# Multi-head latent attention block followed by an FP4-quantized gated feed-forward

A Trainium2 kernel in raw Bass, and a series of changes to it. Each change is traced through the code, then its result is given.

A setup phase loads the weights, fuses some projections on the tensor engine and quantizes the feed-forward weights to FP4 blocks on the vector engine. A loop over `B` = 8 batches then runs on every engine, each batch holding `NT` = 8 row tiles. For each head the tensor engine writes 16 score tiles, the scalar engine exponentiates them into a four-slot ring `prob`, GpSimd computes the low parts into `prob_lo`, and the tensor engine accumulates the values three steps behind the scores. The vector engine normalizes each half, adds the residual and quantizes the feed-forward activations, and the sync engine stores the result from the two-slot buffer `y`. All cross-engine order comes from counted semaphores; every DMA adds 16 to its semaphore and every compute instruction that signals adds 1.

## The inputs

The reference program's inputs, by name, type and shape:

~~~text
L0_attn_h_t: float32 [8, 1024, 128]
L0_attn_W_DQ: float32 [128, 32]
L0_attn_b_DQ: float32 [32]
L0_attn_W_UQ: float32 [32, 1024]
L0_attn_b_UQ: float32 [1024]
L0_attn_W_DKV: float32 [128, 32]
L0_attn_b_DKV: float32 [32]
L0_attn_W_UK: float32 [32, 1024]
L0_attn_b_UK: float32 [1024]
L0_attn_W_UV: float32 [32, 1024]
L0_attn_b_UV: float32 [1024]
L0_attn_W_QR: float32 [32, 256]
L0_attn_b_QR: float32 [256]
L0_attn_W_KR: float32 [128, 32]
L0_attn_b_KR: float32 [32]
L0_attn_W_O: float32 [1024, 128]
L0_attn_b_O: float32 [128]
L0_ffn_w_gate: float32 [352, 128]
L0_ffn_w_up: float32 [352, 128]
L0_ffn_w_down: float32 [128, 352]
~~~

## The kernel

This version passes the check below.

~~~python
from contextlib import ExitStack
import concourse.bass as bass
from concourse import mybir
F32 = mybir.dt.float32
F32R = mybir.dt.float32r
BF16 = mybir.dt.bfloat16
F16 = mybir.dt.float16
U32 = mybir.dt.uint32
ALU = mybir.AluOpType
ACT = mybir.ActivationFunctionType
AX = mybir.AxisListType
P = 128
LN_EPS = 1e-5
FP4_BLOCK = 16
FP4_MAX = 6.0
FP4_MIN_SCALE = 1e-12
EXPONENT_BITS = 0x7F800000
ROUND_HALF = 1.5 * 2.0 ** 22
TIES_DOWN = 1.0 - 2.0 ** -24
class Chain:
    def __init__(self, sem, per_pass):
        self.sem, self.per_pass = sem, per_pass
    def begin(self, eng, index):
        self.eng, self.base, self.n = eng, index * self.per_pass, 0
    def link(self, ins):
        self.n += 1
        ins.then_inc(self.sem, 1)
        self.eng.wait_ge(self.sem, self.base + self.n)
    def end(self):
        assert self.n == self.per_pass, (self.n, self.per_pass)
def mla_fp4_ffn_kernel(nc, x, W_DQ, b_DQ, W_UQ, b_UQ, W_DKV, b_DKV, W_UK, b_UK, W_UV, b_UV,
                       W_QR, b_QR, W_KR, b_KR, W_O, b_O, w_gate, w_up, w_down, out):
    B, S, D = x.shape
    DC = W_DQ.shape[1]
    DR = W_KR.shape[1]
    H = W_QR.shape[1] // DR
    DK = W_UQ.shape[1] // H
    I = w_gate.shape[0]
    LAT = DC + DR
    NT = S // P
    HALF = 512
    NSTEP = 2 * NT
    CW = 3 * DC + 1
    SCALE = float(DK + DR) ** -0.5
    NRING = 4
    LAG = 3
    IK = [(k, min(P, I - k)) for k in range(0, I, P)]
    NB_X, NB_H = D // FP4_BLOCK, I // FP4_BLOCK
    assert 2 * LAT == P and D == P and DK == P and NT * P == S
    with ExitStack() as ctx:
        def sb(name, shape, dt=F32):
            return ctx.enter_context(nc.sbuf_tensor(name, shape, dt))
        def bank(name):
            return ctx.enter_context(nc.psum_tensor(name, [P, HALF], F32))
        def sem(name):
            return ctx.enter_context(nc.semaphore(name))
        scores_ps = [bank(f"scores_ps{i}") for i in range(2)]
        rowmax_ps = [bank(f"rowmax_ps{i}") for i in range(2)]
        values_ps = [bank(f"values_ps{i}") for i in range(2)]
        miscA, miscB = bank("miscA"), bank("miscB")
        misc = [miscA, miscB]
        ident = sb("ident", [P, P])
        ones_row = sb("ones_row", [1, P])
        minus_half = sb("minus_half", [P, NT])
        wd = sb("wd", [P, 2 * LAT])
        wdq = sb("wdq", [P, DC])
        bias_k = sb("bias_k", [P, 1])
        bias_q = sb("bias_q", [DC, 1])
        wuq = sb("wuq", [DC + 1, H * DK])
        wuk = sb("wuk", [DC, H * DK])
        wuv = sb("wuv", [DC + 1, H * DK])
        wqr = sb("wqr", [DC + 1, H * DR])
        wo = sb("wo", [P, H, D])
        bo_row = sb("bo_row", [1, D])
        bdkv_row = sb("bdkv_row", [1, DC])
        wraw = sb("wraw", [P, 2 * len(IK), P])
        wdown_raw = sb("wdown_raw", [P, I])
        head_t = sb("head_t", [P, 2, 3 * (DC + 1)])
        absorb = sb("absorb", [DC + 1, H, 2 * LAT])
        wvo = sb("wvo", [P, H * DC // P, D])
        bias_row = sb("bias_row", [1, D])
        bias_c = sb("bias_c", [P, DC])
        wq_x = sb("wq_x", [P, 2 * len(IK), P])
        wq_down = sb("wq_down", [P, I])
        wgu_t = sb("wgu_t", [P, 2, I])
        wdown_t = sb("wdown_t", [P, len(IK), D])
        x_in = sb("x_in", [P, NT, D])
        x_keep = sb("x_keep", [P, NT, D])
        stats = sb("stats", [P, NT, 6])
        mean = sb("mean", [P, NT])
        var_eps = sb("var_eps", [P, NT])
        rstd = sb("rstd", [P, NT])
        xn = sb("xn", [P, NT, D])
        xn_t = sb("xn_t", [P, S])
        k_hi2 = sb("k_hi2", [P, S], F32R)
        keys = sb("keys", [P, S], F32R)
        keys_one = sb("keys_one", [LAT + 2, S], F32R)
        cq = sb("cq", [DC + 1, S])
        c_full = sb("c_full", [P, NT, DC])
        c_rest = sb("c_rest", [P, NT, DC])
        cval = sb("cval", [P, NT, CW + 1], BF16)
        q_hi = [sb(f"q_hi{i}", [P, S], F32R) for i in range(2)]
        q_lo = [sb(f"q_lo{i}", [LAT + 2, S], F32R) for i in range(2)]
        tile_max = sb("tile_max", [P, NT, 2])
        row_max = sb("row_max", [P, NT])
        shift_hi = sb("shift_hi", [NT, P], F32R)
        shift_lo = sb("shift_lo", [NT, P], F32R)
        prob = sb("prob", [P, NRING, HALF])
        prob_lo = sb("prob_lo", [P, NRING, HALF], F16)
        prob_hi = prob[:, :, :].bitcast(BF16).rearrange("p r (n two) -> p r n two", two=2)[:, :, :, 1]
        ctx_sum = sb("ctx_sum", [P, 2, 4, DC])
        row_sum_inv = sb("row_sum_inv", [P, 2, 4])
        context = sb("context", [P, NT, H * DC])
        context_t = sb("context_t", [P, H * DC])
        x2 = sb("x2", [P, NT, D])
        stats2 = sb("stats2", [P, NT, 6])
        mean2 = sb("mean2", [P, NT])
        ln_tmp = sb("ln_tmp", [P, 5, NT])
        var_eps2 = sb("var_eps2", [P, NT])
        rstd2 = sb("rstd2", [P, NT])
        x2n = sb("x2n", [P, D])
        xq = sb("xq", [P, D])
        xq_t = sb("xq_t", [P, P])
        tanh_g = sb("tanh_g", [P, I])
        gated = sb("gated", [P, I])
        hidden = sb("hidden", [P, I])
        hq = sb("hq", [P, I])
        hq_t = sb("hq_t", [P, len(IK) * P])
        y = sb("y", [P, 2, D])
        blk_max = sb("blk_max", [P, NB_H])
        blk_scale = sb("blk_scale", [P, NB_H])
        blk_inv = sb("blk_inv", [P, NB_H])
        quant_a = sb("quant_a", [P, I])
        quant_b = sb("quant_b", [P, I])
        x_loaded, w_loaded = sem("x_loaded"), sem("w_loaded")
        out_stored = [sem(f"out_stored{i}") for i in range(2)]
        consts_ready, pool_step = sem("consts_ready"), sem("pool_step")
        setup_pe, setup_act = sem("setup_pe"), sem("setup_act")
        chain_s = Chain(sem("chain_s"), 9 * (2 * len(IK) + 1))
        weights_quantized = sem("weights_quantized")
        x_kept, var_ready, rstd_ready, xn_ready = sem("x_kept"), sem("var_ready"), sem("rstd_ready"), sem("xn_ready")
        xn_transposed, xn_t_ready = sem("xn_transposed"), sem("xn_t_ready")
        k_projected, k_hi_ready, k_lo_ready = sem("k_projected"), sem("k_hi_ready"), sem("k_lo_ready")
        cq_projected, cq_ready = sem("cq_projected"), sem("cq_ready")
        c_projected, c_ready = sem("c_projected"), sem("c_ready")
        chain_a = Chain(sem("chain_a"), 7)
        q_projected, q_hi_ready, q_lo_ready = sem("q_projected"), sem("q_hi_ready"), sem("q_lo_ready")
        probe_ready, probe_reduced = sem("probe_ready"), sem("probe_reduced")
        max_ready, max_transposed = sem("max_ready"), sem("max_transposed")
        shift_ready, shift_loaded = sem("shift_ready"), sem("shift_loaded")
        scores_ready, prob_ready, prob_lo_ready = sem("scores_ready"), sem("prob_ready"), sem("prob_lo_ready")
        prob_used = [sem(f"prob_used{i}") for i in range(NRING)]
        values_used = [sem(f"values_used{i}") for i in range(2)]
        chain_h = Chain(sem("chain_h"), 2)
        context_ready = sem("context_ready")
        ctx_transposed, ctx_t_ready = sem("ctx_transposed"), sem("ctx_t_ready")
        attn_out, x2_ready = sem("attn_out"), sem("x2_ready")
        var2_ready, rstd2_ready = sem("var2_ready"), sem("rstd2_ready")
        xq_ready, xq_transposed, xq_t_ready = sem("xq_ready"), sem("xq_transposed"), sem("xq_t_ready")
        gate_up, tanh_ready, hq_ready = sem("gate_up"), sem("tanh_ready"), sem("hq_ready")
        hq_transposed, hq_t_ready = sem("hq_transposed"), sem("hq_t_ready")
        down, y_ready = sem("down"), sem("y_ready")
        chain_x = Chain(sem("chain_x"), 3)
        chain_f = Chain(sem("chain_f"), 19)
        N_LOADS = 25
        def quantize(dve, chain, dst, src, n):
            rows = src.shape[0]
            nb = n // FP4_BLOCK
            bmax, scale, inv = blk_max[:rows, :nb], blk_scale[:rows, :nb], blk_inv[:rows, :nb]
            a, b = quant_a[:rows, :n], quant_b[:rows, :n]
            def blocks(t):
                return t.rearrange("p (n k) -> p n k", k=FP4_BLOCK)
            def spread(t):
                return t.unsqueeze(2).to_broadcast([rows, nb, FP4_BLOCK])
            chain.link(nc.vector.tensor_reduce(bmax, blocks(src), AX.X, ALU.max, apply_absolute_value=True))
            chain.link(nc.vector.tensor_scalar(scale, bmax, 1.0 / FP4_MAX, FP4_MIN_SCALE, ALU.mult, ALU.max))
            chain.link(nc.vector.reciprocal(inv, scale))
            chain.link(nc.vector.tensor_tensor(blocks(a), blocks(src), spread(inv), ALU.mult))
            chain.link(nc.vector.tensor_scalar(b.bitcast(U32), a.bitcast(U32), EXPONENT_BITS, None, ALU.bitwise_and))
            chain.link(nc.vector.tensor_scalar(b, b, 1.0, ROUND_HALF, ALU.max, ALU.mult))
            chain.link(nc.vector.scalar_tensor_tensor(out=a, in0=a, scalar=TIES_DOWN, in1=b, op0=ALU.mult, op1=ALU.add))
            chain.link(nc.vector.tensor_tensor(a, a, b, ALU.subtract))
            return nc.vector.tensor_tensor(blocks(dst), blocks(a), spread(scale), ALU.mult)
        def aggregate(chain, stats_, mean_, var_eps_):
            total, diff, squares, var, between = (ln_tmp[:, k, :] for k in range(5))
            nc.vector.tensor_tensor(total, stats_[:, :, 1], stats_[:, :, 4], ALU.add)
            nc.vector.tensor_tensor(diff, stats_[:, :, 1], stats_[:, :, 4], ALU.subtract)
            chain.link(nc.vector.tensor_tensor(squares, stats_[:, :, 2], stats_[:, :, 5], ALU.add))
            nc.vector.tensor_scalar(mean_[:, :], total, 0.5, None, ALU.mult)
            nc.vector.tensor_scalar(var, squares, 1.0 / D, LN_EPS, ALU.mult, ALU.add)
            chain.link(nc.vector.scalar_tensor_tensor(out=between, in0=diff, scalar=0.25, in1=diff,
                                                      op0=ALU.mult, op1=ALU.mult))
            return nc.vector.tensor_tensor(var_eps_[:, :], var, between, ALU.add)
        block = ctx.enter_context(nc.Block())
        @block.sync
        def _(sp):
            def load(dst, src):
                sp.dma_start(dst, src).then_inc(w_loaded, 16)
                count[0] += 1
            count = [0]
            sp.dma_start(x_in[:, :, :], x[0].rearrange("(j p) d -> p j d", p=P)).then_inc(x_loaded, 16)
            for r in range(2):
                load(wd[:, r * LAT:r * LAT + DC], W_DKV)
                load(wd[:, r * LAT + DC:(r + 1) * LAT], W_KR)
                load(bias_k[r * LAT:r * LAT + DC, :], b_DKV.rearrange("(p a) -> p a", a=1))
                load(bias_k[r * LAT + DC:(r + 1) * LAT, :], b_KR.rearrange("(p a) -> p a", a=1))
            load(wdq[:, :], W_DQ)
            load(bias_q[:, :], b_DQ.rearrange("(p a) -> p a", a=1))
            load(wuq[0:DC, :], W_UQ)
            load(wuq[DC:DC + 1, :], b_UQ.rearrange("(a n) -> a n", a=1))
            load(wuk[:, :], W_UK)
            load(wuv[0:DC, :], W_UV)
            load(wuv[DC:DC + 1, :], b_UV.rearrange("(a n) -> a n", a=1))
            load(wqr[0:DC, :], W_QR)
            load(wqr[DC:DC + 1, :], b_QR.rearrange("(a n) -> a n", a=1))
            load(wo[:, :, :], W_O.rearrange("(h p) n -> p h n", p=P))
            load(bo_row[:, :], b_O.rearrange("(a n) -> a n", a=1))
            load(bdkv_row[:, :], b_DKV.rearrange("(a n) -> a n", a=1))
            for g, w in enumerate((w_gate, w_up)):
                full = len(IK) - 1
                load(wraw[:, g * len(IK):g * len(IK) + full, :], w[0:full * P, :].rearrange("(t p) n -> p t n", p=P))
                load(wraw[0:IK[-1][1], g * len(IK) + full, :], w[full * P:I, :])
            load(wdown_raw[:, :], w_down)
            assert count[0] == N_LOADS, count
            def batch(b, last):
                for h in range(H):
                    n = b * H + h
                    sp.wait_ge(shift_ready, 2 * (n + 1))
                    sp.dma_start(q_lo[h % 2][LAT:LAT + 1, :].bitcast(F32).rearrange("a (j s) -> a j s", s=P), shift_hi[:, :].bitcast(F32))\
                      .then_inc(shift_loaded, 16)
                    sp.dma_start(q_lo[h % 2][LAT + 1:LAT + 2, :].bitcast(F32).rearrange("a (j s) -> a j s", s=P), shift_lo[:, :].bitcast(F32))\
                      .then_inc(shift_loaded, 16)
                    if h == 0 and not last:
                        sp.wait_ge(xn_ready, b + 1)
                        sp.wait_ge(x_kept, b + 1)
                        sp.dma_start(x_in[:, :, :], x[bass.ds(b + 1, 1), :, :].rearrange("a (j p) d -> p (a j) d", p=P))\
                          .then_inc(x_loaded, 16)
                for j in range(NT):
                    sp.wait_ge(y_ready, b * NT + j + 1)
                    sp.dma_start(out[bass.ds(b, 1), j * P:(j + 1) * P, :].rearrange("a p d -> (a p) d"), y[:, j % 2, :])\
                      .then_inc(out_stored[j % 2], 16)
            with sp.Fori(0, B - 1) as b:
                batch(b, False)
            batch(B - 1, True)
            for r in range(2):
                sp.wait_ge(out_stored[r], 16 * B * NT // 2)
        @block.gpsimd
        def _(pool):
            pool.memset(ident[:, :], 0.0).then_inc(pool_step, 1)
            pool.wait_ge(pool_step, 1)
            pool.affine_select(out=ident[:, :], in_=ident[:, :], compare_op=ALU.not_equal, fill=1.0, base=0,
                               pattern=[[-1, P]], channel_multiplier=1).then_inc(consts_ready, 1)
            with pool.Fori(0, B) as b:
                pool.wait_ge(var_ready, b + 1)
                pool.wait_ge(consts_ready, 6)
                pool.tensor_tensor(rstd[:, :], var_eps[:, :], minus_half[:, :], ALU.pow).then_inc(rstd_ready, 1)
                for h in range(H):
                    n = b * H + h
                    for u in range(NSTEP):
                        r = u % NRING
                        pool.wait_ge(prob_ready, NSTEP * n + u + 1)
                        pool.tensor_tensor(prob_lo[:, r, :], prob[:, r, :], prob_hi[:, r, :], ALU.subtract)\
                            .then_inc(prob_lo_ready, 1)
                pool.wait_ge(var2_ready, b + 1)
                pool.tensor_tensor(rstd2[:, :], var_eps2[:, :], minus_half[:, :], ALU.pow).then_inc(rstd2_ready, 1)
        @block.scalar
        def _(act):
            act.wait_ge(w_loaded, 16 * N_LOADS)
            for r in range(2):
                nc.scalar.mul(absorb[:, :, r * LAT + DC:(r + 1) * LAT], wqr[:, :].rearrange("p (h d) -> p h d", h=H), SCALE)
            for h in range(H):
                act.wait_ge(setup_pe, 2 * h + 1)
                nc.scalar.copy(head_t[:, h % 2, :], miscA[:, 0:3 * (DC + 1)]).then_inc(setup_act, 1)
                act.wait_ge(setup_pe, 2 * h + 2)
                for r in range(2):
                    nc.scalar.mul(absorb[:, h, r * LAT:r * LAT + DC], miscB[0:DC + 1, 0:DC], SCALE).then_inc(setup_act, 1)
                row = h * DC % P
                nc.scalar.copy(wvo[row:row + DC, h * DC // P, :], miscB[0:DC, P:2 * P]).then_inc(setup_act, 1)
            act.wait_ge(setup_pe, 2 * H + 1)
            nc.scalar.copy(bias_row[:, :], scores_ps[0][0:1, 0:D]).then_inc(setup_act, 1)
            nc.scalar.copy(bias_c[:, :], scores_ps[1][:, 0:DC]).then_inc(setup_act, 1)
            act.wait_ge(setup_pe, 2 * H + 2)
            nc.scalar.copy(wgu_t[:, 0, :], miscA[:, 0:I]).then_inc(setup_act, 1)
            nc.scalar.copy(wgu_t[:, 1, :], miscB[:, 0:I]).then_inc(setup_act, 1)
            act.wait_ge(setup_pe, 2 * H + 3)
            for t, (k, m) in enumerate(IK):
                nc.scalar.copy(wdown_t[0:m, t, :], scores_ps[0][0:m, t * P:(t + 1) * P]).then_inc(setup_act, 1)
            def q_high(n, h):
                for half in range(2):
                    cols = slice(half * HALF, (half + 1) * HALF)
                    act.wait_ge(q_projected, 2 * n + half + 1)
                    nc.scalar.copy(q_hi[h % 2][:, cols], misc[half][:, :]).then_inc(q_hi_ready, 1)
            with act.Fori(0, B) as b:
                act.wait_ge(x_loaded, 16 * (b + 1))
                nc.scalar.copy(x_keep[:, :, :], x_in[:, :, :]).then_inc(x_kept, 1)
                for half in range(2):
                    cols = slice(half * HALF, (half + 1) * HALF)
                    act.wait_ge(xn_transposed, 2 * b + half + 1)
                    nc.scalar.copy(xn_t[:, cols], misc[half][:, :]).then_inc(xn_t_ready, 1)
                for half in range(2):
                    cols = slice(half * HALF, (half + 1) * HALF)
                    act.wait_ge(k_projected, 2 * b + half + 1)
                    for rows, dst in ((slice(0, LAT), keys), (slice(0, LAT), keys_one), (slice(LAT, P), k_hi2)):
                        nc.scalar.activation(dst[rows, cols], misc[half][rows, :], ACT.Identity,
                                             bias=bias_k[rows, 0:1]).then_inc(k_hi_ready, 1)
                for half in range(2):
                    cols = slice(half * HALF, (half + 1) * HALF)
                    act.wait_ge(cq_projected, 2 * b + half + 1)
                    nc.scalar.activation(cq[0:DC, cols], misc[half][0:DC, :], ACT.Identity,
                                         bias=bias_q[:, 0:1]).then_inc(cq_ready, 1)
                q_high(b * H, 0)
                q_high(b * H + 1, 1)
                for h in range(H):
                    n = b * H + h
                    for u in range(NSTEP):
                        act.wait_ge(scores_ready, NSTEP * n + u + 1)
                        act.wait_ge(prob_used[u % NRING], NSTEP // NRING * n + u // NRING)
                        nc.scalar.activation(prob[:, u % NRING, :], scores_ps[u % 2][:, :], ACT.Exp).then_inc(prob_ready, 1)
                    if h + 2 < H:
                        q_high(n + 2, h + 2)
                for j in range(NT):
                    act.wait_ge(ctx_transposed, b * NT + j + 1)
                    nc.scalar.copy(context_t[:, :], miscA[:, 0:H * DC]).then_inc(ctx_t_ready, 1)
                for j in range(NT):
                    i = b * NT + j
                    act.wait_ge(xq_transposed, i + 1)
                    nc.scalar.copy(xq_t[:, :], miscA[:, 0:P]).then_inc(xq_t_ready, 1)
                    act.wait_ge(gate_up, i + 1)
                    nc.scalar.activation(tanh_g[:, :], miscB[:, 0:I], ACT.Tanh, scale=0.5).then_inc(tanh_ready, 1)
                    act.wait_ge(hq_transposed, i + 1)
                    for t, (k, m) in enumerate(IK):
                        nc.scalar.copy(hq_t[0:m, t * P:(t + 1) * P], miscA[0:m, t * P:(t + 1) * P]).then_inc(hq_t_ready, 1)
        @block.vector
        def _(dve):
            nc.vector.memset(ones_row[:, :], 1.0).then_inc(consts_ready, 1)
            nc.vector.memset(minus_half[:, :], -0.5).then_inc(consts_ready, 1)
            nc.vector.memset(keys_one[LAT:LAT + 2, :].bitcast(F32), 1.0).then_inc(consts_ready, 1)
            nc.vector.memset(cq[DC:DC + 1, :], 1.0).then_inc(consts_ready, 1)
            nc.vector.memset(cval[:, :, 3 * DC:CW], 1.0).then_inc(consts_ready, 1)
            chain_s.begin(dve, 0)
            dve.wait_ge(w_loaded, 16 * N_LOADS)
            for t in range(2 * len(IK)):
                rows = IK[t % len(IK)][1]
                chain_s.link(quantize(dve, chain_s, wq_x[0:rows, t, :], wraw[0:rows, t, :], D))
            chain_s.link(quantize(dve, chain_s, wq_down[:, :], wdown_raw[:, :], I))
            chain_s.end()
            def q_low(n, h):
                for half in range(2):
                    cols = slice(half * HALF, (half + 1) * HALF)
                    dve.wait_ge(q_hi_ready, 2 * n + half + 1)
                    nc.vector.tensor_tensor(q_lo[h % 2][0:LAT, cols], misc[half][0:LAT, :],
                                            q_hi[h % 2][0:LAT, cols], ALU.subtract).then_inc(q_lo_ready, 1)
            def probe_max(n, k):
                dve.wait_ge(probe_ready, NSTEP * n + k + 1)
                nc.vector.tensor_reduce(tile_max[:, k // 2, k % 2:k % 2 + 1], rowmax_ps[k % 2][:, :], AX.X, ALU.max)\
                    .then_inc(probe_reduced, 1)
            def shift(n):
                dve.wait_ge(probe_reduced, NSTEP * (n + 1))
                nc.vector.tensor_reduce(row_max[:, :], tile_max[:, :, :], AX.X, ALU.max).then_inc(max_ready, 1)
                dve.wait_ge(max_transposed, n + 1)
                nc.vector.tensor_scalar(shift_hi[:, :], miscA[0:NT, 0:P], -1.0, None, ALU.mult).then_inc(shift_ready, 1)
                dve.wait_ge(shift_ready, 2 * n + 1)
                nc.vector.scalar_tensor_tensor(out=shift_lo[:, :], in0=miscA[0:NT, 0:P], scalar=-1.0, in1=shift_hi[:, :],
                                               op0=ALU.mult, op1=ALU.subtract).then_inc(shift_ready, 1)
            def normalize(n, h, half):
                dve.wait_ge(prob_used[NRING - 1], NSTEP // NRING * n + 2 * half + 2)
                acc = values_ps[half][:, 0:4 * CW].rearrange("p (s c) -> p s c", c=CW)
                nc.vector.tensor_reduce(ctx_sum[:, half, :, :], acc[:, :, 0:3 * DC].rearrange("p s (k d) -> p s d k", k=3),
                                        AX.X, ALU.add)
                ins = nc.vector.reciprocal(row_sum_inv[:, half, :], acc[:, :, 3 * DC])
                chain_h.link(ins)
                nc.vector.tensor_tensor(context[:, 4 * half:4 * half + 4, h * DC:(h + 1) * DC], ctx_sum[:, half, :, :],
                                        row_sum_inv[:, half, :].unsqueeze(2).to_broadcast([P, 4, DC]),
                                        ALU.mult).then_inc(values_used[half], 1)
            with dve.Fori(0, B) as b:
                chain_a.begin(dve, b)
                dve.wait_ge(x_loaded, 16 * (b + 1))
                for j in range(NT):
                    ins = nc.vector.bn_stats(stats[:, j, :], x_in[:, j, :])
                chain_a.link(ins)
                aggregate(chain_a, stats, mean, var_eps).then_inc(var_ready, 1)
                dve.wait_ge(rstd_ready, b + 1)
                for j in range(NT):
                    ins = nc.vector.tensor_scalar(xn[:, j, :], x_in[:, j, :], mean[:, j:j + 1], rstd[:, j:j + 1],
                                                  ALU.subtract, ALU.mult)
                ins.then_inc(xn_ready, 1)
                for half in range(2):
                    cols = slice(half * HALF, (half + 1) * HALF)
                    dve.wait_ge(k_hi_ready, 6 * b + 3 * half + 3)
                    nc.vector.scalar_tensor_tensor(out=keys[LAT:P, cols], in0=misc[half][LAT:P, :],
                                                   scalar=bias_k[LAT:P, 0:1], in1=k_hi2[LAT:P, cols],
                                                   op0=ALU.add, op1=ALU.subtract).then_inc(k_lo_ready, 1)
                dve.wait_ge(c_projected, b + 1)
                dve.wait_ge(setup_act, 4 * H + 2)
                cp = miscA[:, 0:NT * DC].rearrange("p (j d) -> p j d", d=DC)
                chain_a.link(nc.vector.tensor_tensor(c_full[:, :, :], cp, bias_c[:, :].unsqueeze(1).to_broadcast([P, NT, DC]),
                                                     ALU.add))
                hi, mid, lo = (cval[:, :, (2 - k) * DC:(3 - k) * DC] for k in range(3))
                chain_a.link(nc.vector.tensor_copy(hi, c_full[:, :, :]))
                chain_a.link(nc.vector.tensor_tensor(c_rest[:, :, :], c_full[:, :, :], hi, ALU.subtract))
                chain_a.link(nc.vector.tensor_copy(mid, c_rest[:, :, :]))
                nc.vector.tensor_tensor(lo, c_rest[:, :, :], mid, ALU.subtract).then_inc(c_ready, 1)
                chain_a.end()
                q_low(b * H, 0)
                q_low(b * H + 1, 1)
                for k in range(NSTEP):
                    probe_max(b * H, k)
                shift(b * H)
                for h in range(H):
                    n = b * H + h
                    chain_h.begin(dve, n)
                    if h + 1 < H:
                        for k in range(NSTEP):
                            probe_max(n + 1, k)
                    normalize(n, h, 0)
                    if h + 1 < H:
                        shift(n + 1)
                    normalize(n, h, 1)
                    if h + 2 < H:
                        q_low(n + 2, h + 2)
                    chain_h.end()
                chain_x.begin(dve, b)
                for j in range(NT):
                    dve.wait_ge(attn_out, b * NT + j + 1)
                    if j == 0:
                        dve.wait_ge(x_kept, b + 1)
                    ins = nc.vector.tensor_tensor(x2[:, j, :], miscB[:, 0:D], x_keep[:, j, :], ALU.add)
                    ins.then_inc(x2_ready, 1)
                    dve.wait_ge(x2_ready, b * NT + j + 1)
                    ins = nc.vector.bn_stats(stats2[:, j, :], x2[:, j, :])
                chain_x.link(ins)
                aggregate(chain_x, stats2, mean2, var_eps2).then_inc(var2_ready, 1)
                dve.wait_ge(rstd2_ready, b + 1)
                chain_x.end()
                for j in range(NT):
                    i = b * NT + j
                    chain_f.begin(dve, i)
                    chain_f.link(nc.vector.tensor_scalar(x2n[:, :], x2[:, j, :], mean2[:, j:j + 1], rstd2[:, j:j + 1],
                                                         ALU.subtract, ALU.mult))
                    quantize(dve, chain_f, xq[:, :], x2n[:, :], D).then_inc(xq_ready, 1)
                    dve.wait_ge(gate_up, i + 1)
                    dve.wait_ge(tanh_ready, i + 1)
                    chain_f.link(nc.vector.scalar_tensor_tensor(out=gated[:, :], in0=tanh_g[:, :], scalar=1.0,
                                                                in1=miscB[:, 0:I], op0=ALU.add, op1=ALU.mult))
                    chain_f.link(nc.vector.scalar_tensor_tensor(out=hidden[:, :], in0=gated[:, :], scalar=0.5,
                                                                in1=miscA[:, 0:I], op0=ALU.mult, op1=ALU.mult))
                    quantize(dve, chain_f, hq[:, :], hidden[:, :], I).then_inc(hq_ready, 1)
                    chain_f.end()
                    dve.wait_ge(down, i + 1)
                    dve.wait_ge(out_stored[j % 2], 16 * (b * (NT // 2) + j // 2))
                    nc.vector.tensor_tensor(y[:, j % 2, :], miscB[:, 0:D], x2[:, j, :], ALU.add).then_inc(y_ready, 1)
        @block.tensor
        def _(pe):
            mm = nc.tensor.matmul
            tr = nc.tensor.transpose
            pe.wait_ge(w_loaded, 16 * N_LOADS)
            pe.wait_ge(consts_ready, 6)
            W = DC + 1
            mm(scores_ps[1][:, 0:DC], ones_row[:, :], bdkv_row[:, :], start=True, stop=True)
            for h in range(H):
                cols = slice(h * DK, (h + 1) * DK)
                if h > 0:
                    pe.wait_ge(setup_act, 4 * h)
                tr(miscA[:, 0:W], wuq[:, cols], ident[0:W, 0:W])
                tr(miscA[:, W:W + DC], wuk[:, cols], ident[0:DC, 0:DC])
                mm(miscA[:, W + DC:2 * W], ones_row[:, :], ones_row[:, 0:1], start=True, stop=True)
                tr(miscA[:, 2 * W:3 * W], wuv[:, cols], ident[0:W, 0:W]).then_inc(setup_pe, 1)
                pe.wait_ge(setup_act, 4 * h + 1)
                ht = head_t[:, h % 2, :]
                mm(miscB[0:W, 0:DC], ht[:, 0:W], ht[:, W:W + DC], start=True, stop=True)
                mm(miscB[0:DC, P:2 * P], ht[:, 2 * W:2 * W + DC], wo[:, h, :], start=True, stop=True)
                mm(scores_ps[0][0:1, 0:D], ht[:, 3 * W - 1:3 * W], wo[:, h, :], start=(h == 0), stop=False)\
                    .then_inc(setup_pe, 1)
            mm(scores_ps[0][0:1, 0:D], ones_row[:, 0:1], bo_row[:, :], start=False, stop=True).then_inc(setup_pe, 1)
            pe.wait_ge(setup_act, 4 * H + 2)
            pe.wait_ge(chain_s.sem, chain_s.per_pass)
            for g in range(2):
                for t, (k, m) in enumerate(IK):
                    last = tr(misc[g][:, k:k + m], wq_x[0:m, g * len(IK) + t, :], ident[0:m, 0:m])
            last.then_inc(setup_pe, 1)
            for t, (k, m) in enumerate(IK):
                last = tr(scores_ps[0][0:m, t * P:(t + 1) * P], wq_down[:, k:k + m], ident[:, :])
            last.then_inc(setup_pe, 1)
            pe.wait_ge(setup_act, 4 * H + 4 + len(IK))
            def q_project(n, h):
                if h == 0:
                    pe.wait_ge(c_ready, b_now[0] + 1)
                    pe.wait_ge(cq_ready, 2 * (b_now[0] + 1))
                else:
                    pe.wait_ge(q_hi_ready, 2 * n)
                    pe.wait_ge(q_lo_ready, 2 * n)
                    if h >= 2:
                        pe.wait_ge(shift_ready, 2 * n)
                for half in range(2):
                    mm(misc[half][:, :], absorb[:, h, :], cq[:, half * HALF:(half + 1) * HALF], start=True, stop=True)\
                        .then_inc(q_projected, 1)
            def probe(n, h, k):
                if k == 0:
                    pe.wait_ge(q_hi_ready, 2 * (n + 1))
                if h > 0 or k >= 2:
                    pe.wait_ge(probe_reduced, NSTEP * n + k - 1)
                j, half = k // 2, k % 2
                mm(rowmax_ps[half][:, :], q_hi[h % 2][:, j * P:(j + 1) * P], keys[:, half * HALF:(half + 1) * HALF],
                   start=True, stop=True).then_inc(probe_ready, 1)
            def shift_turn(n, h):
                pe.wait_ge(max_ready, n + 1)
                done = 2 * (n + 1) if h > 0 else 2 * (n + 2)
                pe.wait_ge(q_hi_ready, done)
                pe.wait_ge(q_lo_ready, done)
                tr(miscA[0:NT, 0:P], row_max[:, :], ident[:, :]).then_inc(max_transposed, 1)
            def score(n, h, u):
                half, t = u // NT, u % NT
                cols = slice(half * HALF, (half + 1) * HALF)
                if u == 0:
                    pe.wait_ge(shift_loaded, 32 * (n + 1))
                    pe.wait_ge(q_lo_ready, 2 * (n + 1))
                if u >= 2:
                    pe.wait_ge(prob_ready, NSTEP * n + u - 1)
                bank_ = scores_ps[u % 2]
                mm(bank_[:, :], keys[:, t * P:(t + 1) * P], q_hi[h % 2][:, cols], start=True, stop=False)
                mm(bank_[:, :], keys_one[:, t * P:(t + 1) * P], q_lo[h % 2][:, cols], start=False, stop=True)\
                    .then_inc(scores_ready, 1)
            def values(n, v):
                half, t, r = v // NT, v % NT, v % NRING
                if t == 0:
                    pe.wait_ge(values_used[half], n)
                pe.wait_ge(prob_ready, NSTEP * n + v + 1)
                pe.wait_ge(prob_lo_ready, NSTEP * n + v + 1)
                for s in range(4):
                    blk = slice(s * P, (s + 1) * P)
                    mm(values_ps[half][:, s * CW:(s + 1) * CW], prob_hi[:, r, blk], cval[:, t, 0:CW],
                       start=(t == 0 and s == 0), stop=False, skip_group_check=True)
                    last = mm(values_ps[half][:, s * CW + DC:(s + 1) * CW], prob_lo[:, r, blk], cval[:, t, DC:CW],
                              start=False, stop=(t == NT - 1), skip_group_check=True)
                last.then_inc(prob_used[r], 1)
            PROBES = [2, 1] * 5 + [1]
            b_now = [None]
            with pe.Fori(0, B) as b:
                b_now[0] = b
                pe.wait_ge(xn_ready, b + 1)
                for j in range(NT):
                    last = tr(misc[j // 4][:, j % 4 * P:(j % 4 + 1) * P], xn[:, j, :], ident[:, :])
                    if j % 4 == 3:
                        last.then_inc(xn_transposed, 1)
                pe.wait_ge(xn_t_ready, 2 * (b + 1))
                for half in range(2):
                    mm(misc[half][:, :], wd[:, :], xn_t[:, half * HALF:(half + 1) * HALF], start=True, stop=True)\
                        .then_inc(k_projected, 1)
                for half in range(2):
                    pe.wait_ge(k_hi_ready, 6 * b + 3 * half + 3)
                    pe.wait_ge(k_lo_ready, 2 * b + half + 1)
                    mm(misc[half][0:DC, :], wdq[:, :], xn_t[:, half * HALF:(half + 1) * HALF], start=True, stop=True)\
                        .then_inc(cq_projected, 1)
                pe.wait_ge(cq_ready, 2 * b + 1)
                for j in range(NT):
                    last = mm(miscA[:, j * DC:(j + 1) * DC], xn_t[:, j * P:(j + 1) * P], wd[:, 0:DC], start=True, stop=True)
                last.then_inc(c_projected, 1)
                q_project(b * H, 0)
                q_project(b * H + 1, 1)
                for k in range(NSTEP):
                    probe(b * H, 0, k)
                shift_turn(b * H, 0)
                for h in range(H):
                    n = b * H + h
                    k = 0
                    for u in range(NSTEP + LAG):
                        if u < NSTEP:
                            score(n, h, u)
                        if h + 1 < H:
                            if u < len(PROBES):
                                for _ in range(PROBES[u]):
                                    probe(n + 1, h + 1, k)
                                    k += 1
                            if u == 13:
                                shift_turn(n + 1, h + 1)
                        if u == NSTEP and h + 2 < H:
                            q_project(n + 2, h + 2)
                        if u >= LAG:
                            values(n, u - LAG)
                for half in range(2):
                    pe.wait_ge(values_used[half], H * (b + 1))
                for j in range(NT):
                    i = b * NT + j
                    if j > 0:
                        pe.wait_ge(x2_ready, i)
                    for k in range(2):
                        last = tr(miscA[:, k * P:(k + 1) * P], context[:, j, k * P:(k + 1) * P], ident[:, :])
                    last.then_inc(ctx_transposed, 1)
                    pe.wait_ge(ctx_t_ready, i + 1)
                    for k in range(2):
                        mm(miscB[:, 0:D], context_t[:, k * P:(k + 1) * P], wvo[:, k, :], start=(k == 0), stop=False)
                    mm(miscB[:, 0:D], ones_row[:, :], bias_row[:, :], start=False, stop=True).then_inc(attn_out, 1)
                for j in range(NT):
                    i = b * NT + j
                    pe.wait_ge(xq_ready, i + 1)
                    tr(miscA[:, 0:P], xq[:, :], ident[:, :]).then_inc(xq_transposed, 1)
                    pe.wait_ge(xq_t_ready, i + 1)
                    mm(miscB[:, 0:I], xq_t[:, :], wgu_t[:, 0, :], start=True, stop=True)
                    mm(miscA[:, 0:I], xq_t[:, :], wgu_t[:, 1, :], start=True, stop=True).then_inc(gate_up, 1)
                    pe.wait_ge(hq_ready, i + 1)
                    for t, (k, m) in enumerate(IK):
                        last = tr(miscA[0:m, t * P:(t + 1) * P], hq[:, k:k + m], ident[:, :])
                    last.then_inc(hq_transposed, 1)
                    pe.wait_ge(hq_t_ready, len(IK) * (i + 1))
                    for t, (k, m) in enumerate(IK):
                        last = mm(miscB[:, 0:D], hq_t[0:m, t * P:(t + 1) * P], wdown_t[0:m, t, :],
                                  start=(t == 0), stop=(t == len(IK) - 1))
                    last.then_inc(down, 1)
                pe.wait_ge(y_ready, NT * (b + 1))
_INS = ['h_t', 'W_DQ', 'b_DQ', 'W_UQ', 'b_UQ', 'W_DKV', 'b_DKV', 'W_UK', 'b_UK', 'W_UV', 'b_UV', 'W_QR', 'b_QR',
        'W_KR', 'b_KR', 'W_O', 'b_O']
_INS = [f'L0_attn_{n}' for n in _INS] + ['L0_ffn_w_gate', 'L0_ffn_w_up', 'L0_ffn_w_down']
_OUTS = [((8, 1024, 128), 'float32')]
def kernel(**inputs):
    import numpy as _np
    import concourse.bacc as _bacc
    from concourse import mybir as _mybir
    from concourse.bass_utils import run_bass_kernel_spmd as _run
    nc = _bacc.Bacc("TRN2", target_bir_lowering=False, num_devices=1)
    arrays, args = {}, []
    for name in _INS:
        a = _np.ascontiguousarray(inputs[name])
        arrays[f"in_{name}_dram"] = a
        args.append(nc.dram_tensor(f"in_{name}_dram", a.shape, _mybir.dt.from_np(a.dtype), kind="ExternalInput").ap())
    for i, (shape, dtype) in enumerate(_OUTS):
        dt = _mybir.dt.from_np(_np.dtype(dtype))
        args.append(nc.dram_tensor(f"out_{i}_dram", shape, dt, kind="ExternalOutput").ap())
    mla_fp4_ffn_kernel(nc, *args)
    r = _run(nc, [arrays], core_ids=[0])
    got = tuple(r.results[0][f"out_{i}_dram"] for i in range(len(_OUTS)))
    return got[0]
~~~

## The check

Each version is built for the chip and then run in the instruction-level simulator with its race detector on. The run must end, and the outputs must be finite and agree with the reference within bounds. A version can fail by a data race (a PSUM bank conflict among them), a semaphore race, a deadlock, NaN or inf, wrong values, a read of memory that it has not written, or a refusal by the build. The simulator fills memory that was never written with NaN and refuses most reads of bytes that still belong to an earlier tile.

## Change 1, to the kernel above

~~~diff
--- before.py
+++ after.py
@@ -162,7 +162,7 @@
         down, y_ready = sem("down"), sem("y_ready")
         chain_x = Chain(sem("chain_x"), 3)
         chain_f = Chain(sem("chain_f"), 19)
-        N_LOADS = 25
+        N_LOADS = 23
         def quantize(dve, chain, dst, src, n):
             rows = src.shape[0]
             nb = n // FP4_BLOCK
@@ -214,8 +214,8 @@
             load(wqr[0:DC, :], W_QR)
             load(wqr[DC:DC + 1, :], b_QR.rearrange("(a n) -> a n", a=1))
             load(wo[:, :, :], W_O.rearrange("(h p) n -> p h n", p=P))
-            load(bo_row[:, :], b_O.rearrange("(a n) -> a n", a=1))
-            load(bdkv_row[:, :], b_DKV.rearrange("(a n) -> a n", a=1))
+            sp.dma_start(bo_row[:, :], b_O.rearrange("(a n) -> a n", a=1)).then_inc(out_stored[0], 16)
+            sp.dma_start(bdkv_row[:, :], b_DKV.rearrange("(a n) -> a n", a=1)).then_inc(out_stored[1], 16)
             for g, w in enumerate((w_gate, w_up)):
                 full = len(IK) - 1
                 load(wraw[:, g * len(IK):g * len(IK) + full, :], w[0:full * P, :].rearrange("(t p) n -> p t n", p=P))
@@ -243,7 +243,7 @@
                 batch(b, False)
             batch(B - 1, True)
             for r in range(2):
-                sp.wait_ge(out_stored[r], 16 * B * NT // 2)
+                sp.wait_ge(out_stored[r], 16 * (B * NT // 2 + 1))
         @block.gpsimd
         def _(pool):
             pool.memset(ident[:, :], 0.0).then_inc(pool_step, 1)
@@ -332,6 +332,8 @@
                         nc.scalar.copy(hq_t[0:m, t * P:(t + 1) * P], miscA[0:m, t * P:(t + 1) * P]).then_inc(hq_t_ready, 1)
         @block.vector
         def _(dve):
+            for half in range(2):
+                nc.vector.memset(row_sum_inv[:, half, :], 1.0).then_inc(values_used[half], 1)
             nc.vector.memset(ones_row[:, :], 1.0).then_inc(consts_ready, 1)
             nc.vector.memset(minus_half[:, :], -0.5).then_inc(consts_ready, 1)
             nc.vector.memset(keys_one[LAT:LAT + 2, :].bitcast(F32), 1.0).then_inc(consts_ready, 1)
@@ -363,7 +365,7 @@
                 nc.vector.scalar_tensor_tensor(out=shift_lo[:, :], in0=miscA[0:NT, 0:P], scalar=-1.0, in1=shift_hi[:, :],
                                                op0=ALU.mult, op1=ALU.subtract).then_inc(shift_ready, 1)
             def normalize(n, h, half):
-                dve.wait_ge(prob_used[NRING - 1], NSTEP // NRING * n + 2 * half + 2)
+                dve.wait_ge(prob_used[NRING - 1], NSTEP // NRING * n + 2 * half + 3)
                 acc = values_ps[half][:, 0:4 * CW].rearrange("p (s c) -> p s c", c=CW)
                 nc.vector.tensor_reduce(ctx_sum[:, half, :, :], acc[:, :, 0:3 * DC].rearrange("p s (k d) -> p s d k", k=3),
                                         AX.X, ALU.add)
@@ -447,7 +449,7 @@
                     quantize(dve, chain_f, hq[:, :], hidden[:, :], I).then_inc(hq_ready, 1)
                     chain_f.end()
                     dve.wait_ge(down, i + 1)
-                    dve.wait_ge(out_stored[j % 2], 16 * (b * (NT // 2) + j // 2))
+                    dve.wait_ge(out_stored[j % 2], 16 * (b * (NT // 2) + j // 2 + 1))
                     nc.vector.tensor_tensor(y[:, j % 2, :], miscB[:, 0:D], x2[:, j, :], ALU.add).then_inc(y_ready, 1)
         @block.tensor
         def _(pe):
@@ -455,6 +457,8 @@
             tr = nc.tensor.transpose
             pe.wait_ge(w_loaded, 16 * N_LOADS)
             pe.wait_ge(consts_ready, 6)
+            for r in range(2):
+                pe.wait_ge(out_stored[r], 16)
             W = DC + 1
             mm(scores_ps[1][:, 0:DC], ones_row[:, :], bdkv_row[:, :], start=True, stop=True)
             for h in range(H):
@@ -474,6 +478,8 @@
             mm(scores_ps[0][0:1, 0:D], ones_row[:, 0:1], bo_row[:, :], start=False, stop=True).then_inc(setup_pe, 1)
             pe.wait_ge(setup_act, 4 * H + 2)
             pe.wait_ge(chain_s.sem, chain_s.per_pass)
+            for r in range(NRING):
+                tr(scores_ps[1][:, 0:P], ident[:, :], ident[:, :]).then_inc(prob_used[r], 1)
             for g in range(2):
                 for t, (k, m) in enumerate(IK):
                     last = tr(misc[g][:, k:k + m], wq_x[0:m, g * len(IK) + t, :], ident[0:m, 0:m])
@@ -523,7 +529,7 @@
             def values(n, v):
                 half, t, r = v // NT, v % NT, v % NRING
                 if t == 0:
-                    pe.wait_ge(values_used[half], n)
+                    pe.wait_ge(values_used[half], n + 1)
                 pe.wait_ge(prob_ready, NSTEP * n + v + 1)
                 pe.wait_ge(prob_lo_ready, NSTEP * n + v + 1)
                 for s in range(4):
@@ -578,7 +584,7 @@
                         if u >= LAG:
                             values(n, u - LAG)
                 for half in range(2):
-                    pe.wait_ge(values_used[half], H * (b + 1))
+                    pe.wait_ge(values_used[half], H * (b + 1) + 1)
                 for j in range(NT):
                     i = b * NT + j
                     if j > 0:
~~~

The change gives `out_stored`, `values_used` and `prob_used` one extra early increment each, moves the `bo_row` and `bdkv_row` loads onto `out_stored`, and raises most waits on these semaphores by one step. Two things are to be checked: whether each wait on `out_stored` and `values_used` still stands for the event it guards, and whether each `Exp` writes its `prob` slot only after `values` has read the slot's earlier contents.

`B` and `NT` are 8. Each `out_stored[r]` gets 16 from one row load, then 16 per store, four stores a batch. The tensor engine awaits 16 on both before any matmul that could lead to a store, so 16 means the row landed. Rewriting `y[:, j % 2, :]` awaits 16 * (4b + j // 2 + 1): the load and every earlier store of that slot. SP ends at 528 = 16 * 33. `values_used[half]` gets one from the `memset` and one per `normalize`, so `n + 1` still names head n-1's normalization, and `H * (b + 1) + 1` the batch's last.

`Exp` at step u still awaits 4n + u // 4 on `prob_used`, which the setup transpose leaves one `values` call short. It also awaits `scores_ready`, incremented by `score(n, h, u)`. With `LAG` = 3, `values(n, u - 4)` is issued one iteration before that score; for u < 4 the reader, if there is one, belongs to the previous head. The Trainium skill, "TensorE: Matmul & The Clock Gate", states that matmuls complete in program order. The slot's reads therefore end first, GpSimd's included, because `values` awaited `prob_lo_ready`.

Verdict: it passes the check.

Result: the version passed the check.

## Change 2, to the kernel above

~~~diff
--- before.py
+++ after.py
@@ -447,7 +447,7 @@
                     quantize(dve, chain_f, hq[:, :], hidden[:, :], I).then_inc(hq_ready, 1)
                     chain_f.end()
                     dve.wait_ge(down, i + 1)
-                    dve.wait_ge(out_stored[j % 2], 16 * (b * (NT // 2) + j // 2))
+                    dve.wait_ge(out_stored[j % 2], 16 * (b * (NT // 2) + j // 2 + 1))
                     nc.vector.tensor_tensor(y[:, j % 2, :], miscB[:, 0:D], x2[:, j, :], ALU.add).then_inc(y_ready, 1)
         @block.tensor
         def _(pe):
~~~

The change raises by 16 the `out_stored[j % 2]` count that the vector engine waits for before it writes `y[:, j % 2, :]`. Two things are to be checked: whether the stores that supply each awaited count can be issued before the `y_ready` increment that follows the wait, and whether `y[:, j % 2, :]` is overwritten only after its previous store has finished reading it.

Each `out_stored` semaphore is incremented only by the stores in `batch`, 16 per store and four stores per batch. The store of tile j stands behind `sp.wait_ge(y_ready, b * NT + j + 1)`. `y_ready` has one source, the `tensor_tensor` into `y[:, j % 2, :]` directly after the changed wait. Before tile j, its semaphore can receive 4b + j // 2 stores, while the wait asks for 4b + j // 2 + 1, so it includes the store of tile j itself.

At b = 0, j = 0 the vector engine awaits `out_stored[0]` at 16 and the count is 0. SP holds tile 0's store until `y_ready` is 1, and that increment follows the vector engine's wait. Neither can move. The tensor engine, done with `down` for tile 0, then stands at `xq_ready` 1 of 2, the scalar engine at `xq_transposed` 1 of 2, and GpSimd at `var_ready` 1 of 2.

The buffer's first rewrite is at j = 2, with a count of 32 that includes tile 0's store. No overwrite could precede a read there, but execution never gets past j = 0.

Verdict: it deadlocks.

Result: the version deadlocked.

~~~text
DeadlockException: Deadlock detected!
simulate(): machine quiescent with 35 timeline(s) still parked — deadlock:
  core 0 I-1746: parked on SemWait { wait: SyncWait { sync_type: semaphore, id: 151, ant_name: Some("xq_transposed"), wait_mode: sem_ge_reg, wait_value: None, wait_reg: Some("Activation_tmp_1017") }, receive_overhead_ns: 8 }
  core 0 I-1748: parked on DeviceAcquire { device: Engine { engine: Activation, component: WAIT_STAGE }, role: OTHER, parts: DeviceParts { mask: 65535, mode: 0 } }
  core 0 I-1750: parked on DeviceAcquire { device: Engine { engine: Activation, component: WAIT_STAGE }, role: OTHER, parts: DeviceParts { mask: 65535, mode: 0 } }
  core 0 I-1751: parked on DeviceAcquire { device: Engine { engine: Activation, component: WAIT_STAGE }, role: OTHER, parts: DeviceParts { mask: 65535, mode: 0 } }
[cut]
~~~

## Change 3, on top of change 1

~~~diff
--- before.py
+++ after.py
@@ -314,7 +314,7 @@
                     n = b * H + h
                     for u in range(NSTEP):
                         act.wait_ge(scores_ready, NSTEP * n + u + 1)
-                        act.wait_ge(prob_used[u % NRING], NSTEP // NRING * n + u // NRING)
+                        act.wait_ge(prob_used[u % NRING], NSTEP // NRING * n + u // NRING + 1)
                         nc.scalar.activation(prob[:, u % NRING, :], scores_ps[u % 2][:, :], ACT.Exp).then_inc(prob_ready, 1)
                     if h + 2 < H:
                         q_high(n + 2, h + 2)
~~~

The change raises by one the `prob_used[u % NRING]` count that the scalar engine waits for before each `Exp` into `prob`. Two things are to be checked: whether every awaited count is reached by tensor-engine instructions that do not themselves depend on that `Exp`, and whether the count, with the setup transposes' increments included, stands for the `values` call that last read the slot.

`last.then_inc(prob_used[r], 1)` closes every `values` call, with r = v % 4. With `LAG` = 3, `values(n, u - 4)` is issued in iteration u - 1, before `score(n, h, u)`. It awaits `prob_ready` and `prob_lo_ready` at 16n + u - 3, which come from the `Exp` of step u - 4 and GpSimd's subtraction after it. The furthest `Exp` awaited ahead of it is step u - 3, by `score(n, h, u - 1)`. `shift_turn` at u = 13 depends on `normalize(n, h, 0)`, which needs `values(n, 7)` from iteration 10. The setup transposes precede the batch loop. No supplier of an awaited count depends on the `Exp` that awaits it.

Each slot gets one setup increment and 16 / 4 = 4 per head. The awaited 4n + u // 4 + 1 is therefore the setup one, four for each earlier head, and u // 4 of this head. The last of these is `values(n, u - 4)`, or `values(n - 1, u + 12)` for u < 4; at n = 0, u < 4 the slot has no earlier reader. `values` had awaited `prob_lo_ready`, so GpSimd's read of the slot is over as well.

Verdict: it passes the check.

Result: the version passed the check.

## Change 4, on top of change 3

~~~diff
--- before.py
+++ after.py
@@ -457,8 +457,6 @@
             tr = nc.tensor.transpose
             pe.wait_ge(w_loaded, 16 * N_LOADS)
             pe.wait_ge(consts_ready, 6)
-            for r in range(2):
-                pe.wait_ge(out_stored[r], 16)
             W = DC + 1
             mm(scores_ps[1][:, 0:DC], ones_row[:, :], bdkv_row[:, :], start=True, stop=True)
             for h in range(H):
~~~

The change removes the tensor engine's two waits for `out_stored[r]` to reach 16 before its setup matmuls. Two things are to be checked: whether the later waits on `out_stored` still count the right stores before `y` is rewritten, and whether the remaining waits on `w_loaded` and `consts_ready` establish that `bdkv_row` and `bo_row` have landed before the matmuls read them.

At b = 0 the vector engine's wait asks `out_stored[0]` for 16 at j = 0 and `out_stored[1]` for 16 at j = 1. The stores of these tiles stand behind the `y_ready` increments after those waits, so each first 16 is the row load, fully landed. Every later store likewise follows a wait that counted all earlier transfers on its semaphore. Tile j awaits 16 * (4b + j // 2 + 1), the load plus every earlier store of that slot, and SP ends at 16 * 33 = 528.

`w_loaded` at 16 * 23 = 368 does not count the two rows, but SP issues both before `load(wdown_raw[:, :], w_down)`. The Trainium skill, "DMA: Bandwidth & Descriptors", states that a semaphore increment lands only after every earlier write from its SDMA engine, and that 128 outer rows use all 16 engines. `wdown_raw` has 128 partitions. The full 368 includes its 16 increments, one per engine, each behind any row write on that engine. Both rows are in place when the matmuls read them; `consts_ready` covers `ones_row` and `ident`.

Verdict: it passes the check.

Result: the version passed the check.
